# TensorE schedule around the layer boundaries of the two-layer GNN kernel: filler matmuls at the loop drains and the order of the first edge block's products

A Trainium2 kernel in raw Bass, reviewed for correctness before it was run.

## The reference

~~~python
import numpy as np
import jax
import jax.numpy as jnp
def _softmax(x, axis=-1):
    return jax.nn.softmax(x, axis=axis)
def _gelu(x):
    return jax.nn.gelu(x, approximate=True)
def _silu(x):
    return jax.nn.silu(x)
def _sigmoid(x):
    return jax.nn.sigmoid(x)
def _layernorm(x, axis=-1, eps=1e-05):
    m = jnp.mean(x, axis=axis, keepdims=True)
    v = jnp.var(x, axis=axis, keepdims=True)
    return (x - m) / jnp.sqrt(v + eps)
def _scatter_add(tgt, idx, src, axis=0):
    return tgt.at[idx].add(src)
def _segment_sum(src, seg, n):
    return jax.ops.segment_sum(src, seg, n)
kernel_name = 'mk_gnn_resnorm_d2_gnn_r32_7a5b5e'
def setup_inputs(seed: int=0):
    np.random.seed(seed)
    _w = jnp.asarray
    def _rec_inputs():
        import jax
        import jax.numpy as jnp
        _gk = jax.random.key(seed)
        x = -8.776e-05 + 1 * jax.random.normal(jax.random.fold_in(_gk, 1), (625, 256), jnp.float32)
        _s = jax.random.randint(jax.random.fold_in(_gk, 2), (10000,), 0, 625, jnp.int32)
        _d = jax.random.randint(jax.random.fold_in(_gk, 3), (10000,), 0, 625, jnp.int32)
        _loop = jnp.arange(625, dtype=jnp.int32)
        src = jnp.concatenate([_s, _d, _loop])
        dst = jnp.concatenate([_d, _s, _loop])
        _o = jnp.argsort(dst, stable=True)
        src = src[_o]
        dst = dst[_o]
        edge_attr_256 = -8.513e-05 + 0.999844 * jax.random.normal(jax.random.fold_in(_gk, 12), (20625, 256), jnp.float32)
        edge_attr_64 = 0.000312547 + 1.00004 * jax.random.normal(jax.random.fold_in(_gk, 13), (20625, 64), jnp.float32)
        return (x, src, dst, edge_attr_256, edge_attr_64)
    x, src, dst, edge_attr_256, edge_attr_64 = _rec_inputs()
    def _L0_gnn_setup():
        import jax, jax.numpy as jnp
        import numpy as np
        N_NODES = 625
        N_EDGES = 10000
        IN_F = 256
        OUT_F = 256
        EDGE_F = 256
        def _mlp2(x, W1, b1, W2, b2):
            return jax.nn.relu(x @ W1 + b1) @ W2 + b2
        key = jax.random.key(seed)
        ks = jax.random.split(key, 12)
        def lin(k, fan_in, shape):
            bound = 1.0 / np.sqrt(fan_in)
            return jax.random.uniform(k, shape, jnp.float32, -bound, bound)
        node_feat = jax.random.normal(ks[0], (N_NODES, IN_F), jnp.float32)
        edge_feat = jax.random.normal(ks[1], (N_EDGES, EDGE_F), jnp.float32)
        src = jax.random.randint(ks[2], (N_EDGES,), 0, N_NODES, jnp.int32)
        dst = jax.random.randint(ks[3], (N_EDGES,), 0, N_NODES, jnp.int32)
        We1 = lin(ks[4], EDGE_F, (EDGE_F, 2 * EDGE_F))
        be1 = lin(ks[5], EDGE_F, (2 * EDGE_F,))
        We2 = lin(ks[6], 2 * EDGE_F, (2 * EDGE_F, IN_F))
        be2 = lin(ks[7], 2 * EDGE_F, (IN_F,))
        Wn1 = lin(ks[8], IN_F, (IN_F, 2 * IN_F))
        bn1 = lin(ks[9], IN_F, (2 * IN_F,))
        Wn2 = lin(ks[10], 2 * IN_F, (2 * IN_F, OUT_F))
        bn2 = lin(ks[11], 2 * IN_F, (OUT_F,))
        eps = jnp.zeros((1,), jnp.float32)
        return {'node_feat': node_feat, 'edge_feat': edge_feat, 'src': src, 'dst': dst, 'We1': We1, 'be1': be1, 'We2': We2, 'be2': be2, 'Wn1': Wn1, 'bn1': bn1, 'Wn2': Wn2, 'bn2': bn2, 'eps': eps}
    _L0_gnn_all = _L0_gnn_setup()
    _L0_gnn_in = {k: v for k, v in _L0_gnn_all.items() if k in ('We1', 'be1', 'We2', 'be2', 'Wn1', 'bn1', 'Wn2', 'bn2', 'eps')}
    del _L0_gnn_all
    def _L1_gnn_setup():
        import jax, jax.numpy as jnp
        import numpy as np
        N, E, H, DE = (10000, 250000, 256, 64)
        EPS = 1e-05
        def _lin_init(k, fan_in, shape):
            s = 1.0 / np.sqrt(fan_in)
            return jax.random.uniform(k, shape, jnp.float32, -s, s)
        key = jax.random.key(seed)
        ks = jax.random.split(key, 12)
        x = jax.random.normal(ks[0], (N, H), jnp.float32)
        edge_index = jax.random.randint(ks[1], (2, E), 0, N)
        edge_attr = jax.random.normal(ks[2], (E, DE), jnp.float32)
        d_in = H + DE
        W1 = _lin_init(ks[3], d_in, (d_in, H))
        b1 = _lin_init(ks[4], d_in, (H,))
        W2 = _lin_init(ks[5], H, (H, H))
        b2 = _lin_init(ks[6], H, (H,))
        Wg = _lin_init(ks[7], d_in, (d_in, H))
        bg = _lin_init(ks[8], d_in, (H,))
        gamma = jnp.ones((H,), jnp.float32)
        beta = jnp.zeros((H,), jnp.float32)
        return {'x': x, 'edge_index': edge_index, 'edge_attr': edge_attr, 'W1': W1, 'b1': b1, 'W2': W2, 'b2': b2, 'Wg': Wg, 'bg': bg, 'gamma': gamma, 'beta': beta}
    _L1_gnn_all = _L1_gnn_setup()
    _L1_gnn_in = {k: v for k, v in _L1_gnn_all.items() if k in ('W1', 'b1', 'W2', 'b2', 'Wg', 'bg', 'gamma', 'beta')}
    del _L1_gnn_all
    return {'x': x, 'src': src, 'dst': dst, 'edge_attr_256': edge_attr_256, 'edge_attr_64': edge_attr_64, 'L0_gnn_We1': _L0_gnn_in['We1'], 'L0_gnn_be1': _L0_gnn_in['be1'], 'L0_gnn_We2': _L0_gnn_in['We2'], 'L0_gnn_be2': _L0_gnn_in['be2'], 'L0_gnn_Wn1': _L0_gnn_in['Wn1'], 'L0_gnn_bn1': _L0_gnn_in['bn1'], 'L0_gnn_Wn2': _L0_gnn_in['Wn2'], 'L0_gnn_bn2': _L0_gnn_in['bn2'], 'L0_gnn_eps': _L0_gnn_in['eps'], 'L1_gnn_W1': _L1_gnn_in['W1'], 'L1_gnn_b1': _L1_gnn_in['b1'], 'L1_gnn_W2': _L1_gnn_in['W2'], 'L1_gnn_b2': _L1_gnn_in['b2'], 'L1_gnn_Wg': _L1_gnn_in['Wg'], 'L1_gnn_bg': _L1_gnn_in['bg'], 'L1_gnn_gamma': _L1_gnn_in['gamma'], 'L1_gnn_beta': _L1_gnn_in['beta']}
def reference(x, src, dst, edge_attr_256, edge_attr_64, L0_gnn_We1, L0_gnn_be1, L0_gnn_We2, L0_gnn_be2, L0_gnn_Wn1, L0_gnn_bn1, L0_gnn_Wn2, L0_gnn_bn2, L0_gnn_eps, L1_gnn_W1, L1_gnn_b1, L1_gnn_W2, L1_gnn_b2, L1_gnn_Wg, L1_gnn_bg, L1_gnn_gamma, L1_gnn_beta):
    import jax
    import jax.numpy as jnp
    def _L0_gnn_ref(node_feat, edge_feat, src, dst, We1, be1, We2, be2, Wn1, bn1, Wn2, bn2, eps):
        import jax, jax.numpy as jnp
        import numpy as np
        N_NODES = 625
        N_EDGES = 10000
        IN_F = 256
        OUT_F = 256
        EDGE_F = 256
        def _mlp2(x, W1, b1, W2, b2):
            return jax.nn.relu(x @ W1 + b1) @ W2 + b2
        e = _mlp2(edge_feat, We1, be1, We2, be2)
        msg = jax.nn.relu(node_feat[src] + e)
        out_h = jax.ops.segment_sum(msg, dst, num_segments=N_NODES)
        out = _mlp2((1.0 + eps[0]) * node_feat + out_h, Wn1, bn1, Wn2, bn2)
        return out
    def _L1_gnn_ref(x, edge_index, edge_attr, W1, b1, W2, b2, Wg, bg, gamma, beta):
        import jax, jax.numpy as jnp
        import numpy as np
        N, E, H, DE = (10000, 250000, 256, 64)
        EPS = 1e-05
        def _lin_init(k, fan_in, shape):
            s = 1.0 / np.sqrt(fan_in)
            return jax.random.uniform(k, shape, jnp.float32, -s, s)
        src, dst = (edge_index[0], edge_index[1])
        ei = jnp.concatenate([x[src], edge_attr], axis=-1)
        core = jnp.maximum(ei @ W1 + b1, 0.0) @ W2 + b2
        gate = jax.nn.sigmoid(ei @ Wg + bg)
        msg = gate * core
        agg = jax.ops.segment_sum(msg, dst, num_segments=x.shape[0])
        out = agg + x
        mu = jnp.mean(out, axis=-1, keepdims=True)
        var = jnp.var(out, axis=-1, keepdims=True)
        out = (out - mu) * jax.lax.rsqrt(var + EPS) * gamma + beta
        return out
    edge_index = jnp.stack([src, dst])
    x = _layernorm(x + _L0_gnn_ref(x, edge_attr_256, src, dst, L0_gnn_We1, L0_gnn_be1, L0_gnn_We2, L0_gnn_be2, L0_gnn_Wn1, L0_gnn_bn1, L0_gnn_Wn2, L0_gnn_bn2, L0_gnn_eps), axis=-1)
    x = _layernorm(x + _L1_gnn_ref(x, edge_index, edge_attr_64, L1_gnn_W1, L1_gnn_b1, L1_gnn_W2, L1_gnn_b2, L1_gnn_Wg, L1_gnn_bg, L1_gnn_gamma, L1_gnn_beta), axis=-1)
    return x
_drawn_inputs = setup_inputs
def setup_inputs(seed=0):
    import zlib
    import numpy as np
    out = dict(_drawn_inputs(seed))
    spreads = {'L1_gnn_gamma': (1.0, 0.2), 'L1_gnn_beta': (0.0, 0.1)}
    factors = {'L0_gnn_be1': 5.742, 'L0_gnn_bn1': 8.0, 'L0_gnn_bn2': 8.0, 'L1_gnn_bg': 6.117}
    for name, (base, spread) in spreads.items():
        noise = np.random.default_rng([zlib.crc32(name.encode()), seed]).standard_normal(out[name].shape)
        drawn = base * np.exp(spread * noise) if base else spread * noise
        out[name] = jnp.asarray(drawn.astype(out[name].dtype))
    for name, factor in factors.items():
        out[name] = (out[name] * factor).astype(out[name].dtype)
    return out
~~~

## The kernel before

This version passed the check below.

Parts that the change does not touch are left out, as marked.

~~~python
from contextlib import ExitStack
import concourse.bass as bass
from concourse import mybir
F32 = mybir.dt.float32
F32R = mybir.dt.float32r
BF16 = mybir.dt.bfloat16
I32 = mybir.dt.int32
U32 = mybir.dt.uint32
ALU = mybir.AluOpType
ACT = mybir.ActivationFunctionType
AX = mybir.AxisListType
P = 128
NODES = 625
NT = 5
NP = NODES // NT
NHALF = (320, 305)
FIN_GROUPS = ((0, 3), (3, 5))
EDGES = 20625
BLK = 512
TPB = BLK // P
NBLK = -(-EDGES // BLK)
LAST_TILES = -(-(EDGES - (NBLK - 1) * BLK) // (2 * P)) * 2
TILES = (NBLK - 1) * TPB + LAST_TILES
FULL_TILES = EDGES // P
TAIL = EDGES - FULL_TILES * P
D = 256
KD = D // P
HID = 512
KH = HID // P
DE = 64
WIN = 64
NWIN = -(-NODES // WIN)
ACC = NODES + WIN - 1
LN_EPS = 1e-5
WARM_START, WARM_NODE, WARM_EDGE = 20, 12, 40
PAD_DST = -100000
LAG = 5
PAIRS = (NBLK - LAG) // 2 - 1
assert LAG + 2 * PAIRS == NBLK - 2 and 2 * DE == P and TPB == 4
def run_steps(eng, step, last, first=0, pairs=PAIRS):
    for b in range(first, LAG):
        step(b, b // 2, b % 2)
    with eng.Fori(0, pairs) as i:
        step(2 * i + LAG, i + LAG // 2, LAG % 2)
        step(2 * i + LAG + 1, i + (LAG + 1) // 2, (LAG + 1) % 2)
    for b in range(LAG + 2 * pairs, last + 1):
        step(b, b // 2, b % 2)
def at_least(b, k):
    return b >= k if isinstance(b, int) else True
def inside(b):
    return 0 <= b < NBLK if isinstance(b, int) else True
def tiles_of(b):
    return LAST_TILES if isinstance(b, int) and b == NBLK - 1 else TPB
def pairs_of(b):
    return tiles_of(b) // 2
def gnn_two_layers(nc, x, xT, src, dst, dst_first, efT, eaT, We1, be1, We2, be2, Wn1, bn1, Wn2, bn2, eps,
                   W1, b1, W2, b2, Wg, bg, gamma, beta, out):
    with ExitStack() as ctx:
        def sb(name, shape, dt=F32):
            return ctx.enter_context(nc.sbuf_tensor(name, shape, dt))
        def sem(name):
            return ctx.enter_context(nc.semaphore(name))
        def two(name):
            return [sem(name + "0"), sem(name + "1")]
        xtab = nc.dram_tensor("xtab", [NODES, D], F32, kind="Internal").ap()
        ptab = nc.dram_tensor("ptab", [NODES, 2 * D], F32, kind="Internal").ap()
        we1_raw = sb("we1_raw", [P, KD, HID])
        we2_raw = sb("we2_raw", [P, KH, D])
        w2_raw = sb("w2_raw", [P, KD, D])
        wp_raw = sb("wp_raw", [P, 2 * D])
        we1 = [sb(f"we1_{n}", [P, KD, HID], F32R) for n in "hl"]
        we2 = [sb(f"we2_{n}", [P, KH, D], F32R) for n in "hl"]
        w2 = [sb(f"w2_{n}", [P, KD, D], F32R) for n in "hl"]
        wp_hi = sb("wp_hi", [P, 2 * D], F32R)
        wp = sb("wp", [P, 2 * D], F32R)
        wx = sb("wx", [P, KD, 2 * D])
        wn1 = sb("wn1", [P, KD, HID])
        wn2 = sb("wn2", [P, KH, D])
        b2pad_raw = sb("b2pad_raw", [P, D])
        b2hi = sb("b2hi", [P, D], F32R)
        b2r = sb("b2r", [P, D], F32R)
        ones_r = sb("ones_r", [P, P], F32R)
        be1c = sb("be1c", [P, KH])
        bn1c = sb("bn1c", [P, KH])
        be2b = sb("be2b", [P, D])
        bn2b = sb("bn2b", [NP, D])
        bpb = sb("bpb", [NP, 2 * D])
        ones1 = sb("ones1", [1, P])
        ones_f = sb("ones_f", [P, P])
        gamma_b = sb("gamma_b", [P, D])
        beta_b = sb("beta_b", [P, D])
        epsp1 = sb("epsp1", [P, 1])
        ident = sb("ident", [P, P])
        xn = sb("xn", [NP, NT, D])
        acc = sb("acc", [P, KD, ACC])
        hT = sb("hT", [P, KD, NODES])
        yn = sb("yn", [NP, NT, D])
        xb2 = yn
        x1 = sb("x1", [NP, NT, D])
        stats = sb("stats", [NP, NT, 6])
        mv = sb("mv", [NP, NT, 2])
        sd = sb("sd", [NP, NT])
        rstd = sb("rstd", [NP, NT])
        shift = sb("shift", [NP, NT])
        ln_eps = sb("ln_eps", [NP, 1])
        table_in = sb("table_in", [1, 1])
        src_all = sb("src_all", [P, TILES], I32)
        src_slot = sb("src_slot", [P, 2, TPB], I32)
        turn = sb("turn", [1, 1])
        dst_i = sb("dst_i", [P, TILES], I32)
        dst_f = sb("dst_f", [P, TILES])
        dst_r = sb("dst_r", [P, TILES])
        first_i = sb("first_i", [1, NBLK], I32)
        first_f = sb("first_f", [1, NBLK])
        clamp = sb("clamp", [P, TILES])
# ... lines 116 to 132 left out
        bank = [ctx.enter_context(nc.psum_tensor(f"bank{i}", [P, 512], F32)) for i in range(8)]
# ... lines 134 to 139 left out
        L = [{n: sem(f"{n}_l{k}") for n in
              ("hi_done", "lo_done", "h_mm", "h_evac", "hl_done", "z_mm", "window_mm", "m_done", "mp0_done", "rest_done", "mp1_done", "mp2_done",
               "slot_done", "oh_done", "acc_done", "u_mm", "rh_done", "rl_done",
               "gate_in", "gate_done", "mp2_pool", "summed", "all_summed")} for k in range(2)]
        loaded = [two("loaded_l0_"), two("loaded_l1_")]
# ... lines 145 to 151 left out
        block = ctx.enter_context(nc.Block())
        def all_gathered(b, half):
            return 64 * half + 16 * tiles_of(b)
        node_starts = (0, NHALF[0])
        def rows(w, n):
            return w.rearrange("(k p) n -> p k n", p=P)
        @block.sync
        def _(sp):
            def load0(b, half, q):
                if at_least(b, 2):
                    sp.wait_ge(L[0]["lo_done"], b - 1)
                sp.dma_start(raw[:, q, :, 0:tiles_of(b) * P], efT[:, :, bass.ds(b * BLK, tiles_of(b) * P)]).then_inc(loaded[0][q], 16)
            def load1(b, half, q):
                if at_least(b, 2):
                    sp.wait_ge(L[1]["lo_done"], b - 1)
                else:
                    sp.wait_ge(L[0]["lo_done"], NBLK)
                sp.dma_start(raw[0:DE, q, 0, 0:tiles_of(b) * P], eaT[:, bass.ds(b * BLK, tiles_of(b) * P)]).then_inc(loaded[1][q], 16)
                sp.dma_start(raw[DE:P, q, 0, 0:tiles_of(b) * P], eaT[:, bass.ds(b * BLK, tiles_of(b) * P)]).then_inc(loaded[1][q], 16)
# ... lines 171 to 209 left out
        def _(pool):
# ... lines 211 to 213 left out
            def slots(k, b, q):
                nc.gpsimd.tensor_copy(src_slot[:, q, 0:tiles_of(b)], src_all[:, bass.ds(b * TPB, tiles_of(b))]).then_inc(L[k]["slot_done"], 1)
            def gather(k, b, half, q, table, width):
                if at_least(b, 2):
                    pool.wait_ge(L[k]["m_done" if k == 0 else "gate_in"], 2 * (b - 1))
                    if k == 1:
# ... lines 220 to 222 left out
                for t in range(tiles_of(b)):
# ... lines 224 to 226 left out
                    ).then_inc(gathered[k][q], 16)
                if at_least(b, 1):
                    pool.wait_ge(gathered[k][1 - q], 64 * (half + (q == 1)))
                if not isinstance(b, int) or b + 1 < NBLK:
                    slots(k, b + 1, 1 - q)
                else:
                    slots(k, 0, 1 - q)
            def lo(k, b, q, n):
                pool.wait_ge(L[k]["hi_done"], b + 1)
                if at_least(b, 2):
                    pool.wait_ge(L[k]["h_mm" if k == 0 else "u_mm"], (b - 1) * (KH if k == 0 else 2))
                elif k == 1:
                    pool.wait_ge(L[0]["h_mm"], NBLK * KH)
                e = tiles_of(b) * P
                nc.gpsimd.tensor_tensor(xl[:, q, 0:n, 0:e], raw[:, q, 0:n, 0:e], xh[:, q, 0:n, 0:e].bitcast(F32),
                                        ALU.subtract).then_inc(L[k]["lo_done"], 1)
            def step0(b, half, q):
                gather(0, b, half, q, xtab, D)
                if not isinstance(b, int) or b + 2 < NBLK:
                    lo(0, b + 2, q, KD)
            lo(0, 0, 0, KD)
# ... lines 248 to 260 left out
            def part2_last(b, q):
                pool.wait_ge(L[1]["mp1_done"], 2 * b + pairs_of(b))
                t = tiles_of(b) - 1
                nc.gpsimd.tensor_tensor(mp[2][:, q, t, :], mf[:, q, t, :], mp[1][:, q, t, :],
                                        ALU.subtract).then_inc(L[1]["mp2_pool"], 1)
            def step1(b, half, q):
                if not isinstance(b, int) or b + 1 < NBLK:
                    gather(1, b + 1, half + (q == 1), 1 - q, ptab, 2 * D)
                if inside(b - 2):
                    part2_last(b - 2, q)
                if not isinstance(b, int) or b + 1 < NBLK:
                    lo(1, b + 1, 1 - q, 1)
            pool.wait_ge(gathered[0][0], all_gathered(NBLK - 1, (NBLK - 1) // 2))
# ... lines 274 to 285 left out
        def _(act):
            def hi(k, b, half, q, n):
                act.wait_ge(loaded[k][q], (16 if k == 0 else 32) * (half + 1))
                if at_least(b, 2):
                    act.wait_ge(L[k]["h_mm" if k == 0 else "u_mm"], (b - 1) * (KH if k == 0 else 2))
                    act.wait_ge(L[k]["lo_done"], b - 1)
                elif k == 1:
                    act.wait_ge(L[0]["h_mm"], NBLK * KH)
                e = tiles_of(b) * P
                nc.scalar.activation(xh[:, q, 0:n, 0:e], raw[:, q, 0:n, 0:e], ACT.Copy).then_inc(L[k]["hi_done"], 1)
            hi(0, 0, 0, 0, KD)
            act.wait_ge(s_we1, 16)
# ... lines 298 to 305 left out
            def h_chunk(b, q, m):
                n = KH * b + m
                act.wait_ge(L[0]["h_mm"], n + 1)
                if at_least(b, 2):
                    act.wait_ge(L[0]["z_mm"], 2 * (b - 1))
                e = tiles_of(b) * P
                nc.scalar.activation(hh[:, q, m, 0:e], bank[m][:, 0:e], ACT.Relu, bias=be1c[:, m:m + 1])
                if m >= 2 or at_least(b, 1):
                    act.wait_ge(L[0]["hl_done"], n - 1)
                nc.scalar.activation(hf[:, m % 2, 0:e], bank[m][:, 0:e], ACT.Relu, bias=be1c[:, m:m + 1]).then_inc(L[0]["h_evac"], 1)
            def part0(k, b, q, c):
                tiles = slice(2 * c, 2 * c + 2)
                act.wait_ge(L[k]["m_done"], 2 * b + c + 1)
                if at_least(b, 2):
                    act.wait_ge(L[k]["summed"], b - 1)
                elif k == 1:
                    act.wait_ge(L[0]["summed"], NBLK)
                nc.scalar.activation(mp[0][:, q, tiles, :], mf[:, q, tiles, :],
                                     ACT.Relu if k == 0 else ACT.Copy).then_inc(L[k]["mp0_done"], 1)
            def part1(k, b, q, c):
                tiles = slice(2 * c, 2 * c + 2)
                act.wait_ge(L[k]["rest_done"], 2 * b + c + 1)
                nc.scalar.activation(mp[1][:, q, tiles, :], mf[:, q, tiles, :], ACT.Copy).then_inc(L[k]["mp1_done"], 1)
            def step0(b, half, q):
                second = inside(b - 2) and pairs_of(b - 2) == 2
                if second:
                    part0(0, b - 2, q, 1)
# ... lines 333 to 339 left out
                if inside(b - 1):
                    part0(0, b - 1, 1 - q, 0)
                if not isinstance(b, int) or b + 2 < NBLK:
                    hi(0, b + 2, half + 1, q, KD)
                if inside(b - 1):
                    part1(0, b - 1, 1 - q, 0)
# ... lines 346 to 376 left out
            def rh(b, q, k):
                act.wait_ge(L[1]["h_mm"], KD * b + k + 1)
                if at_least(b, 2):
                    act.wait_ge(L[1]["z_mm"], 2 * (b - 1))
                e = tiles_of(b) * P
                nc.scalar.activation(hh[:, q, k, 0:e], bank[k][:, 0:e], ACT.Relu).then_inc(L[1]["rh_done"], 1)
            def step1(b, half, q):
                if inside(b):
                    rh(b, q, 0)
                if inside(b - 2) and pairs_of(b - 2) == 2:
                    part1(1, b - 2, q, 1)
                if inside(b):
                    rh(b, q, 1)
                if inside(b - 1):
                    gates(b - 1, 1 - q)
                if not isinstance(b, int) or b + 1 < NBLK:
                    hi(1, b + 1, half + (q == 1), 1 - q, 1)
                if inside(b - 1):
                    part0(1, b - 1, 1 - q, 0)
                    if pairs_of(b - 1) == 2:
                        part0(1, b - 1, 1 - q, 1)
                    part1(1, b - 1, 1 - q, 0)
            run_steps(act, step1, NBLK + 1, pairs=PAIRS - 1)
            nc.scalar.activation(table_in[:, :], ln_eps[0:1, :], ACT.Sqrt)
            for n in range(2 * len(FIN_GROUPS)):
                first, end = FIN_GROUPS[n % len(FIN_GROUPS)]
                root(NT + n + 1, slice(first, end))
            for g, (first, end) in enumerate(FIN_GROUPS):
                act.wait_ge(shift_done, g + 1)
                for t in range(first, end):
                    nc.scalar.activation(yn[:, t, :], yn[:, t, :], ACT.Identity, bias=shift[:, t:t + 1],
                                         scale=rstd[:, t:t + 1]).then_inc(res_done, 1)
        @block.tensor
        def _(pe):
            def scatter(k, b, q, gen):
                S = L[k]
                pe.wait_ge(S["mp2_done"], 2 * b + pairs_of(b))
                if k == 1:
                    pe.wait_ge(S["mp2_pool"], b + 1)
                for w in range(NWIN if gen else 1):
                    n = NWIN * b + w if gen else b
                    u = w % 2 if gen else q
                    pe.wait_ge(S["oh_done"], n + 1)
                    if at_least(b, 2) or w >= 2 or (gen and at_least(b, 1)):
                        pe.wait_ge(S["acc_done"], n - 1)
                    for f in range(KD):
                        for t in range(tiles_of(b)):
                            for part, m in enumerate(mp):
                                mm = nc.tensor.matmul(bank[6 + u][:, f * WIN:(f + 1) * WIN], m[:, q, t, f * P:(f + 1) * P],
                                                      onehot[:, u, t, :], start=(t == 0 and part == 0),
                                                      stop=(t == tiles_of(b) - 1 and part == len(mp) - 1))
                    mm.then_inc(S["summed" if w == (NWIN - 1 if gen else 0) else "window_mm"], 1)
            def h_mm(b, q, chunks=range(KH)):
                pe.wait_ge(L[0]["hi_done"], b + 1)
                pe.wait_ge(L[0]["lo_done"], b + 1)
                e = tiles_of(b) * P
                for m in chunks:
                    if at_least(b, 1):
                        pe.wait_ge(L[0]["h_evac"], KH * (b - 1) + m + 1)
                    passes = [(k, w, v) for k in range(KD) for w, v in ((0, xh), (0, xl), (1, xh))]
                    for n, (k, w, v) in enumerate(passes):
                        mm = nc.tensor.matmul(bank[m][:, 0:e], we1[w][:, k, m * P:(m + 1) * P], v[:, q, k, 0:e],
                                              start=(n == 0), stop=(n == len(passes) - 1))
                    mm.then_inc(L[0]["h_mm"], 1)
            def z_mm(b, q):
                pe.wait_ge(L[0]["hl_done"], KH * (b + 1))
                for c in range(pairs_of(b)):
                    if at_least(b, 1):
                        pe.wait_ge(L[0]["m_done"], 2 * (b - 1) + c + 1)
                    for t in (2 * c, 2 * c + 1):
                        passes = [(k, w, v) for k in range(KH) for v, w in ((hh, 0), (hh, 1), (hl, 0))]
                        for n, (k, w, v) in enumerate(passes):
                            mm = nc.tensor.matmul(bank[4 + c][:, (t % 2) * D:(t % 2 + 1) * D], v[:, q, k, t * P:(t + 1) * P],
                                                  we2[w][:, k, :], start=(n == 0), stop=(n == len(passes) - 1))
                    mm.then_inc(L[0]["z_mm"], 1)
            def layer0(gen):
                def step(b, half, q):
                    if inside(b):
                        h_mm(b, q)
                    if inside(b - 1):
                        z_mm(b - 1, 1 - q)
                    if inside(b - 2):
                        scatter(0, b - 2, q, gen)
                run_steps(pe, step, NBLK + 1, first=1)
            def keep_warm(n, spare=bank[7]):
                for _ in range(n):
                    nc.tensor.matmul(spare[:, 0:P], ones_f[:, :], ones_f[:, :], start=True, stop=True)
            pe.wait_ge(prep, 1)
            keep_warm(WARM_START)
            pe.wait_ge(prep, 2)
            nc.tensor.matmul(bank[6][:, 0:NBLK], ones1[0:1, :], first_f[0:1, :], start=True, stop=True).then_inc(base_ps, 1)
            pe.wait_ge(hi_w, 1)
            pe.wait_ge(lo_w, 1)
            h_mm(0, 0, chunks=range(2))
            pe.wait_ge(prep, 8)
            nc.tensor.matmul(bank[7][:, 0:1], ones_f[:, :], off[:, :], start=True, stop=True).then_inc(off_ps, 1)
            h_mm(0, 0, chunks=range(2, KH))
            pe.wait_ge(flag_ready, 1)
            outside = pe.value_load(off_i[0:1, 0:1], min_val=0, max_val=1)
            pe.wait_ge(hi_w, 2)
            pe.wait_ge(lo_w, 2)
            with pe.If(outside < 1):
                layer0(False)
            with pe.Else():
                layer0(True)
            keep_warm(WARM_NODE, bank[0])
            pe.wait_ge(s_nodew, 16 * 10)
            for c in range(2):
                cols = slice(node_starts[c], node_starts[c] + NHALF[c])
                pe.wait_ge(h0_ready, c + 1)
                for m in range(KH):
                    if c == 1:
                        pe.wait_ge(r1_done, m + 1)
                    for k in range(KD):
                        mm = nc.tensor.matmul(bank[m][:, 0:NHALF[c]], wn1[:, k, m * P:(m + 1) * P], hT[:, k, cols],
                                              start=(k == 0), stop=(k == KD - 1))
                    mm.then_inc(n1_mm, 1)
            def n2(t):
                pe.wait_ge(r1_done, KH if (t + 1) * NP <= NHALF[0] else 2 * KH)
                if t >= 2:
                    pe.wait_ge(y_done, t - 1)
                for k in range(KH):
                    mm = nc.tensor.matmul(bank[4 + t % 2][0:NP, 0:D], r1T[:, k, t * NP:(t + 1) * NP], wn2[:, k, :],
                                          start=(k == 0), stop=(k == KH - 1))
                mm.then_inc(n2_mm, 1)
            def x1_t(t):
                pe.wait_ge(x1_done, t + 1)
                if t >= 2:
                    pe.wait_ge(xt_done, t - 1)
                for k in range(KD):
                    mm = nc.tensor.transpose(bank[t % 2][:, k * P:k * P + NP], x1[:, t, k * P:(k + 1) * P], ident[0:NP, 0:NP])
                mm.then_inc(xt_mm, 1)
            def node_products(t):
                pe.wait_ge(xt_done, t + 1)
                if t >= 2:
                    pe.wait_ge(p_done, t - 1)
                for k in range(KD):
                    mm = nc.tensor.matmul(bank[2 + t % 2][0:NP, :], acc[:, k, t * NP:(t + 1) * NP], wx[:, k, :],
                                          start=(k == 0), stop=(k == KD - 1))
                mm.then_inc(p_mm, 1)
            n2(0)
            n2(1)
            n2(2)
            x1_t(0)
            n2(3)
            x1_t(1)
            node_products(0)
            n2(4)
            x1_t(2)
            node_products(1)
            x1_t(3)
            node_products(2)
            x1_t(4)
            node_products(3)
            node_products(4)
            def th_mm(b, half, q):
                pe.wait_ge(gathered[1][q], all_gathered(b, half))
                e = tiles_of(b) * P
                for k in range(KD):
                    if at_least(b, 1):
                        pe.wait_ge(L[1]["rl_done"], KD * (b - 1) + k + 1)
                    for t in range(tiles_of(b)):
                        nc.tensor.matmul(bank[k][:, t * P:(t + 1) * P], xg[:, q, t, k * P:(k + 1) * P], ident[:, :],
                                         is_transpose=True, start=(t == 0), stop=False, skip_group_check=True)
                    if k == 0:
                        pe.wait_ge(L[1]["hi_done"], b + 1)
                        pe.wait_ge(L[1]["lo_done"], b + 1)
                    for n, v in enumerate((xh, xl)):
                        mm = nc.tensor.matmul(bank[k][:, 0:e], wp[:, k * P:(k + 1) * P], v[:, q, 0, 0:e],
                                              start=False, stop=(n == 1), skip_group_check=True)
                    mm.then_inc(L[1]["h_mm"], 1)
            def u_mm(b, q):
                for c in range(pairs_of(b)):
                    if at_least(b, 1):
                        pe.wait_ge(L[1]["gate_in"], 2 * (b - 1) + c + 1)
                    for t in (2 * c, 2 * c + 1):
                        for n, v in enumerate((xh, xl)):
                            mm = nc.tensor.matmul(bank[2 + c][:, (t % 2) * D:(t % 2 + 1) * D], v[:, q, 0, t * P:(t + 1) * P],
                                                  wp[:, D:2 * D], start=(n == 0), stop=(n == 1))
                    mm.then_inc(L[1]["u_mm"], 1)
            def c_tile(b, q, t):
                c = t // 2
                if t == 0:
                    pe.wait_ge(L[1]["rl_done"], KD * (b + 1))
                if t % 2 == 0 and at_least(b, 1):
                    pe.wait_ge(L[1]["m_done"], 2 * (b - 1) + c + 1)
                passes = [(ones_r[:, :], b2r[:, :])]
                passes += [(v[:, q, k, t * P:(t + 1) * P], w2[w][:, k, :]) for k in range(KD) for v, w in ((hh, 0), (hh, 1), (hl, 0))]
                for n, (lhs, rhs) in enumerate(passes):
                    mm = nc.tensor.matmul(bank[4 + c][:, (t % 2) * D:(t % 2 + 1) * D], lhs, rhs, start=(n == 0), stop=(n == len(passes) - 1))
                if t % 2:
                    mm.then_inc(L[1]["z_mm"], 1)
            def layer1(gen):
                def step(b, half, q):
                    if inside(b):
                        th_mm(b, half, q)
                        u_mm(b, q)
                    if inside(b - 1):
                        for t in range(tiles_of(b - 1)):
                            c_tile(b - 1, 1 - q, t)
                    if inside(b - 2):
                        scatter(1, b - 2, q, gen)
                run_steps(pe, step, NBLK + 1)
            pe.wait_ge(hi_w, 5)
            pe.wait_ge(lo_w, 5)
            keep_warm(WARM_EDGE)
            with pe.If(outside < 1):
                layer1(False)
            with pe.Else():
                layer1(True)
            pe.wait_ge(L[1]["all_summed"], 1)
            for t in range(NT):
                for k in range(KD):
                    mm = nc.tensor.transpose(bank[t][0:NP, k * P:(k + 1) * P], acc[:, k, t * NP:(t + 1) * NP], ident[:, :])
                mm.then_inc(fin_mm, 1)
        @block.vector
        def _(dve):
            nprep = [0]
            def p_step(ins):
                nprep[0] += 1
                ins.then_inc(prep, 1)
                dve.wait_ge(prep, nprep[0])
            nc.vector.memset(ones_f[:, :], 1.0)
            nc.vector.memset(ln_eps[:, :], LN_EPS)
            p_step(nc.vector.memset(ones1[:, :], 1.0))
            dve.wait_ge(hi_w, 1)
            nc.vector.tensor_tensor(we1[1][:, :, :], we1_raw[:, :, :],
                                    we1[0][:, :, :].bitcast(F32), ALU.subtract).then_inc(lo_w, 1)
            dve.wait_ge(s_idx, 32)
            p_step(nc.vector.tensor_copy(first_f[:, :], first_i[:, :]))
            p_step(nc.vector.tensor_copy(dst_f[:, :], dst_i[:, :]))
            dve.wait_ge(base_ps, 1)
            full = (NBLK - 1) * TPB
            nc.vector.tensor_tensor(dst_r[:, 0:full].rearrange("p (b t) -> p b t", t=TPB),
                                    dst_f[:, 0:full].rearrange("p (b t) -> p b t", t=TPB),
                                    bank[6][:, 0:NBLK - 1].rearrange("p (b o) -> p b o", o=1).broadcast_to([P, NBLK - 1, TPB]), ALU.subtract)
            p_step(nc.vector.tensor_tensor(dst_r[:, full:TILES], dst_f[:, full:TILES],
                                           bank[6][:, NBLK - 1:NBLK].broadcast_to([P, LAST_TILES]), ALU.subtract))
            p_step(nc.vector.tensor_scalar(clamp[:, :], dst_r[:, :], 0.0, float(WIN - 1), ALU.max, ALU.min))
            p_step(nc.vector.tensor_tensor(clamp[:, :], clamp[:, :], dst_r[:, :], ALU.not_equal))
            p_step(nc.vector.tensor_reduce(off[:, :], clamp[:, 0:FULL_TILES], AX.X, ALU.add))
            p_step(nc.vector.tensor_tensor(off[0:TAIL, :], off[0:TAIL, :], clamp[0:TAIL, FULL_TILES:FULL_TILES + 1], ALU.add))
            dve.wait_ge(s_x, 32)
            for t in range(NT):
                nc.vector.tensor_tensor(xb2[:, t, :], xn[:, t, :], be2b[0:NP, :], ALU.add).then_inc(xb2_ready, 1)
            dve.wait_ge(hi_w, 2)
            nc.vector.tensor_tensor(we2[1][:, :, :], we2_raw[:, :, :], we2[0][:, :, :].bitcast(F32), ALU.subtract).then_inc(lo_w, 1)
            def window_multiplied(S, b, gen, w):
                if w == (NWIN - 1 if gen else 0):
                    dve.wait_ge(S["summed"], b + 1)
                else:
                    dve.wait_ge(S["window_mm"], (NWIN - 1) * b + w + 1)
            def one_hot(k, b, q, gen, w=0):
                S = L[k]
                nt = tiles_of(b)
                u = w % 2 if gen else q
                if gen and w >= 2:
                    window_multiplied(S, b, gen, w - 2)
                elif gen and at_least(b, 1):
                    window_multiplied(S, b - 1, gen, NWIN - 2 + w)
                elif at_least(b, 2) and not gen:
                    window_multiplied(S, b - 2, gen, 0)
                which = dst_f if gen else dst_r
                nc.vector.tensor_tensor(
                    onehot[:, u, 0:nt, :],
                    iota[:, w * WIN:(w + 1) * WIN].rearrange("p (o w) -> p o w", o=1).broadcast_to([P, nt, WIN]),
                    which[:, bass.ds(b * TPB, nt)].rearrange("p (t o) -> p t o", o=1).broadcast_to([P, nt, WIN]),
                    ALU.is_equal).then_inc(S["oh_done"], 1)
            def add_window(k, b, q, gen, w=0):
                S = L[k]
                n = NWIN * b + w if gen else b
                u = w % 2 if gen else q
                window_multiplied(S, b, gen, w)
                if w >= 1 or at_least(b, 1):
                    dve.wait_ge(S["acc_done"], n)
                elif k == 0:
                    dve.wait_ge(acc_zero, 1)
                else:
                    dve.wait_ge(xt_done, NT)
                first = w * WIN if gen else dve.value_load(first_i[0:1, bass.ds(b, 1)], min_val=0, max_val=NODES - 1)
                width = min(WIN, ACC - w * WIN) if gen else WIN
                where = acc[:, :, first:first + width] if gen else acc[:, :, bass.ds(first, WIN)]
                nc.vector.tensor_tensor(
                    where, where, bank[6 + u][:, 0:KD * WIN].rearrange("p (f w) -> p f w", f=KD)[:, :, 0:width],
                    ALU.add).then_inc(S["acc_done"], 1)
            def scatter_all(k, b, q):
                for w in range(NWIN):
                    one_hot(k, b, q, True, w)
                    add_window(k, b, q, True, w)
            def hl_chunk(b, q, m):
                e = tiles_of(b) * P
                dve.wait_ge(L[0]["h_evac"], KH * b + m + 1)
                if at_least(b, 2):
                    dve.wait_ge(L[0]["z_mm"], 2 * (b - 1))
                nc.vector.tensor_tensor(hl[:, q, m, 0:e], hf[:, m % 2, 0:e], hh[:, q, m, 0:e].bitcast(F32), ALU.subtract).then_inc(L[0]["hl_done"], 1)
            def m0(b, half, q, c):
                dve.wait_ge(L[0]["z_mm"], 2 * b + c + 1)
                if c == 0:
                    dve.wait_ge(gathered[0][q], all_gathered(b, half))
                nc.vector.tensor_tensor(mf[:, q, 2 * c:2 * c + 2, :], bank[4 + c][:, :].rearrange("p (t d) -> p t d", t=2),
                                        xg[:, q, 2 * c:2 * c + 2, 0:D], ALU.add).then_inc(L[0]["m_done"], 1)
# ... lines 678 to 686 left out
            def part2(k, b, q, c):
                tiles = slice(2 * c, 2 * c + 2)
                dve.wait_ge(L[k]["mp1_done"], 2 * b + c + 1)
                if k == 1 and c == pairs_of(b) - 1:
                    tiles = slice(2 * c, 2 * c + 1)
                nc.vector.tensor_tensor(mp[2][:, q, tiles, :], mf[:, q, tiles, :], mp[1][:, q, tiles, :],
                                        ALU.subtract).then_inc(L[k]["mp2_done"], 1)
            def layer0(gen):
                def step(b, half, q):
                    second = inside(b - 2) and pairs_of(b - 2) == 2
                    if second:
                        rest(0, b - 2, q, 1)
                    if inside(b - 2) and not gen:
                        one_hot(0, b - 2, q, gen)
                    if inside(b):
# ... lines 702 to 707 left out
                    if inside(b - 1):
                        hb = half - (q == 0)
                        m0(b - 1, hb, 1 - q, 0)
                        rest(0, b - 1, 1 - q, 0)
# ... lines 712 to 774 left out
            for t in range(1, NT):
                products_out(t)
            def gate_sum(b, half, q, c):
                dve.wait_ge(L[1]["u_mm"], 2 * b + c + 1)
                if c == 0:
                    dve.wait_ge(gathered[1][q], all_gathered(b, half))
                nc.vector.tensor_tensor(gate[:, q, 2 * c:2 * c + 2, :], bank[2 + c][:, :].rearrange("p (t d) -> p t d", t=2),
                                        xg[:, q, 2 * c:2 * c + 2, D:2 * D], ALU.add).then_inc(L[1]["gate_in"], 1)
            def rl(b, q, k):
                dve.wait_ge(L[1]["rh_done"], KD * b + k + 1)
                if at_least(b, 2):
                    dve.wait_ge(L[1]["z_mm"], 2 * (b - 1))
                e = tiles_of(b) * P
                nc.vector.scalar_tensor_tensor(out=hl[:, q, k, 0:e], in0=bank[k][:, 0:e], scalar=0.0, in1=hh[:, q, k, 0:e].bitcast(F32),
                                               op0=ALU.max, op1=ALU.subtract).then_inc(L[1]["rl_done"], 1)
            def m1(b, q, c):
                dve.wait_ge(L[1]["z_mm"], 2 * b + c + 1)
                dve.wait_ge(L[1]["gate_done"], b + 1)
                if at_least(b, 2):
                    dve.wait_ge(L[1]["mp2_pool"], b - 1)
                nc.vector.tensor_tensor(mf[:, q, 2 * c:2 * c + 2, :], bank[4 + c][:, :].rearrange("p (t d) -> p t d", t=2),
                                        gate[:, q, 2 * c:2 * c + 2, :], ALU.mult).then_inc(L[1]["m_done"], 1)
            def layer1(gen):
                def step(b, half, q):
                    if inside(b):
                        rl(b, q, 0)
                    if inside(b - 2) and pairs_of(b - 2) == 2:
                        part2(1, b - 2, q, 1)
                    if inside(b):
                        rl(b, q, 1)
                        gate_sum(b, half, q, 0)
                        if pairs_of(b) == 2:
                            gate_sum(b, half, q, 1)
                    if inside(b - 1):
                        m1(b - 1, 1 - q, 0)
                        if pairs_of(b - 1) == 2:
                            m1(b - 1, 1 - q, 1)
                        if not gen:
                            one_hot(1, b - 1, 1 - q, gen)
                        rest(1, b - 1, 1 - q, 0)
                    if inside(b - 3) and not gen:
                        add_window(1, b - 3, 1 - q, gen)
                    if inside(b - 1):
                        if pairs_of(b - 1) == 2:
                            rest(1, b - 1, 1 - q, 1)
                        part2(1, b - 1, 1 - q, 0)
                    if inside(b - 2) and gen:
                        scatter_all(1, b - 2, q)
                run_steps(dve, step, NBLK + 2)
# ... lines 824 to 859 left out
def kernel(**inputs):
# ... lines 861 to 885 left out
    aps = [nc.dram_tensor(k, v.shape, mybir.dt.from_np(v.dtype), kind="ExternalInput").ap() for k, v in arrays.items()]
    aps.append(nc.dram_tensor("out_0", (NODES, D), F32, kind="ExternalOutput").ap())
# ... lines 888 to 891 left out
~~~

## The change

The change keeps TensorE busy where its pipeline would otherwise idle. Filler matmuls into `bank[0]` are added at the last step of each edge loop and before the final transposes, and the node-stage filler is trimmed from 12 to 10. For edge block 0 of layer 1 the gate product `u_mm` needs only the split edge attributes and `wp`, so it is issued ahead of `th_mm`, which must wait for the gathered rows of `ptab`. Explicit waits on `hi_done` and `lo_done` are added to `u_mm` for that block, because it no longer follows the waits inside `th_mm`.

~~~diff
--- before.py
+++ after.py
@@ -31,9 +31,9 @@
 WIN = 64
 NWIN = -(-NODES // WIN)
 ACC = NODES + WIN - 1
 LN_EPS = 1e-5
-WARM_START, WARM_NODE, WARM_EDGE = 20, 12, 40
+WARM_START, WARM_DRAIN, WARM_NODE, WARM_EDGE, WARM_SUMS = 20, 14, 10, 40, 6
 PAD_DST = -100000
 LAG = 5
 PAIRS = (NBLK - LAG) // 2 - 1
 assert LAG + 2 * PAIRS == NBLK - 2 and 2 * DE == P and TPB == 4
@@ -454,8 +454,10 @@
                     if inside(b):
                         h_mm(b, q)
                     if inside(b - 1):
                         z_mm(b - 1, 1 - q)
+                    if not inside(b - 1):
+                        keep_warm(WARM_DRAIN, bank[0])
                     if inside(b - 2):
                         scatter(0, b - 2, q, gen)
                 run_steps(pe, step, NBLK + 1, first=1)
             def keep_warm(n, spare=bank[7]):
@@ -545,8 +547,11 @@
                         mm = nc.tensor.matmul(bank[k][:, 0:e], wp[:, k * P:(k + 1) * P], v[:, q, 0, 0:e],
                                               start=False, stop=(n == 1), skip_group_check=True)
                     mm.then_inc(L[1]["h_mm"], 1)
             def u_mm(b, q):
+                if not at_least(b, 1):
+                    pe.wait_ge(L[1]["hi_done"], b + 1)
+                    pe.wait_ge(L[1]["lo_done"], b + 1)
                 for c in range(pairs_of(b)):
                     if at_least(b, 1):
                         pe.wait_ge(L[1]["gate_in"], 2 * (b - 1) + c + 1)
                     for t in (2 * c, 2 * c + 1):
@@ -567,14 +572,19 @@
                 if t % 2:
                     mm.then_inc(L[1]["z_mm"], 1)
             def layer1(gen):
                 def step(b, half, q):
-                    if inside(b):
+                    if not at_least(b, 1):
+                        u_mm(b, q)
+                        th_mm(b, half, q)
+                    elif inside(b):
                         th_mm(b, half, q)
                         u_mm(b, q)
                     if inside(b - 1):
                         for t in range(tiles_of(b - 1)):
                             c_tile(b - 1, 1 - q, t)
+                    if not inside(b - 1) and at_least(b, 1):
+                        keep_warm(WARM_DRAIN, bank[0])
                     if inside(b - 2):
                         scatter(1, b - 2, q, gen)
                 run_steps(pe, step, NBLK + 1)
             pe.wait_ge(hi_w, 5)
@@ -583,8 +593,9 @@
             with pe.If(outside < 1):
                 layer1(False)
             with pe.Else():
                 layer1(True)
+            keep_warm(WARM_SUMS, bank[0])
             pe.wait_ge(L[1]["all_summed"], 1)
             for t in range(NT):
                 for k in range(KD):
                     mm = nc.tensor.transpose(bank[t][0:NP, k * P:(k + 1) * P], acc[:, k, t * NP:(t + 1) * NP], ident[:, :])
~~~

## The check

The check is the build for the chip, then a run in the instruction-level simulator with its race detector on. The run must end, and the outputs must be finite and agree with the reference within bounds. The ways it can end:

A. it passes
B. a data race: two accesses to the same memory (SBUF, PSUM or DRAM) that nothing orders, a PSUM bank conflict among them
C. a semaphore race: a wait that different increments can meet, or an increment or clear that is not ordered with a wait and can change what the wait sees
D. deadlock or hang: instructions wait on each other for ever, whether the build finds the cycle, the simulator stops, or the run times out
E. NaN or inf turns up in an output or on the way
F. wrong values: finite, but they differ from the reference by more than the check allows
G. a read of memory that was never written or still holds another tile's data, or an access out of bounds
H. the build refuses the kernel: no space, an operand or instruction that the hardware rules do not allow, or a check of the builder such as low-precision accumulation
I. the chip stops the program with an error

## The review, before the run

**Filler at the layer 0 drain.** The loop visits b = 1 to NBLK+1 = 42, and a symbolic b counts as inside, so `if not inside(b - 1)` fires only at b = 42. The last readers of `bank[0]` are ACT's two `h_chunk` activations for block 40. At step 41, `z_mm(40)` waits for `hl_done` ≥ 4·41. DVE reaches that count only after `h_evac`, which follows both reads on ACT. Safe.

**Filler at the layer 1 drain.** `at_least(b, 1)` excludes b = 0, so again only b = 42 fires. `c_tile(40)` has waited for `rl_done` ≥ 82. DVE's `rl` read the bank itself and waited for `rh_done`, so both readers have finished. Safe.

**`WARM_SUMS`.** These writes to `bank[0]` come after the same point and before the final transposes on the same engine. `keep_warm` opens and closes each group, and `ones_f` stays constant. It is defined after `layer0` but before `layer0` is called. Safe.

**Deadlock and counts.** `u_mm(0)` waits for one `hi_done` and one `lo_done` of layer 1. `th_mm(0)` already needed both before its first `h_mm` increment, so no cycle is added. Block 0 still gives two `u_mm` and two `h_mm` increments. Steps 41 and 42 skip both branches.

**Waits that used `u_mm` as proof that `th_mm` had finished.** For block 0 this proof is gone.
- `hi(1, 2)` overwrites `xh[:, 0]` after `u_mm` ≥ 2. ACT runs `rh(1, q, 0)` first, which waits for `h_mm` ≥ 3, so `th_mm(0)` is finished.
- `lo(1, 2)` waits for `hi_done` ≥ 3 and inherits that order.
- `gather(1, 2)` waits for `gate_in` ≥ 2. DVE runs both `rl(0)` calls before `gate_sum(0)`, and they need `rh_done` and therefore `h_mm`. The gathered rows have been read.

**Banks 2 and 3 at the start of layer 1.** This place deserves the least trust. `node_products(t)` writes `bank[2 + t % 2]`, so t = 3 uses bank 3 and t = 4 uses bank 2. DVE's `products_out(t)` drains them. PE's last guard is `pe.wait_ge(p_done, t - 1)` at t = 4, which is `p_done` ≥ 3 and covers `products_out(0..2)` only. The reads by `products_out(3)` and `products_out(4)` may still be pending.

Before the change, `th_mm(0)` waited for `gathered[1][0]` before `u_mm(0)`. Those gathers read `ptab`, which depends on every `products_out`, so that wait also released both banks.

After the change, `u_mm(0)` writes banks 2 and 3 with `start=True` behind only these waits: `hi_w` ≥ 5, `lo_w` ≥ 5, `hi_done` ≥ 1 and `lo_done` ≥ 1. For b = 0 the `gate_in` wait is skipped, and no wait for `p_done` ≥ 5 was added.

The visible bodies do not close the gap. `hi(1, 0)` asks for the edge-attribute load and layer 0's `h_mm`. `lo(1, 0)` asks for `hi_done` and `h_mm`. `load1(0)` asks for layer 0's `lo_done`. DVE-side `lo_w` increments cannot come after the last `products_out`, since `gate_sum` and the layer 1 definitions follow directly.

The 40 matmuls of `WARM_EDGE` give time but no order. The Trainium skill's PSUM page says that TensorE and VectorE accesses to one bank and quadrant need a semaphore between them; here the bytes overlap too.

Only program order in omitted code could rescue this. SP might issue `load1(0)` after waiting on `p_done` for the table stores, or Pool might run `lo(1, 0)` after waiting for `ptab`. The first load and split are independent of `ptab`, so prefetching them is the natural arrangement. In that case nothing orders the two accesses.

**Data and numerics.** `xh`, `xl` and `wp` are ready at `u_mm(0)`. Operands, shapes, dtypes and accumulation order within each group are unchanged.

Chances: A 0.39, B 0.54, C 0.01, D 0.02, E 0.01, F 0.01, G 0.01, H 0.01, I 0.00.

Forecast: B

## The result

The version failed with a data race.

~~~text
PsumBankConflict: PSUM bank conflict (core 0): PE WRITE(bank2) and the earlier DVE READ(bank2) both use PSUM bank 2, partitions 0-31, and nothing orders them: the earlier instruction is DVE instruction #553 and engine PE is only synchronized with DVE instructions through #551. Two engines may not access one 2048-byte PSUM bank within the same 32-partition quadrant at the same time, reads included and whether or not their bytes overlap (here partitions 0-124 on DVE and 0-127 on PE): the bank is one single-ported RAM per partition and the hardware does not arbitrate. On trn2 the NEFF runs to completion and NRT reports TRAINIUM_NC_ERROR_TYPE_PSUM_COLLISION (NRT_EXEC_COMPLETED_WITH_ERR, code 1004), a colliding read can return corrupted data and a colliding Activation or DVE write is mostly dropped; measured for every pairing of a PE write, an Activation read or write and a DVE read or write in one block, clean across quadrants and across banks. Order the two with a semaphore wait, or put them on different banks. (neuron-cc's scheduler fences such pairs, in a pass concourse does not run; Tile serializes the accesses to each PSUM bank.)
Prior Instruction I-10764 : DVE TensorTensor wait:S[p_mm]>=5 out=[dt.float32@mf_gate_set+2048:[[4096, 125], [1, 512]]] in=[dt.float32@bank2_set:[[512, 125], [1, 512]], dt.float32@bpb_set:[[512, 125], [1, 512]]] op=AluOpType.add  update:S[p_done]++1
Current Instruction I-5718 :  PE Matmult wait:S[lo_done_l1]>=1 out=[dt.float32@bank2_set:[[512, 128], [1, 256]]] in=[dt.float32r@wp_set+256:[[512, 128], [1, 256]], dt.float32r@xh_set:[[2048, 128], [1, 128]]] start_tensor_calc=True stop_tensor_calc=False tile_size=(128, 128) tile_position=(0, 0) 
~~~

## The repair

A later version passed the same check. Against the failing version:

~~~diff
--- before.py
+++ after.py
@@ -545,18 +545,19 @@
                         pe.wait_ge(L[1]["lo_done"], b + 1)
                     for n, v in enumerate((xh, xl)):
                         mm = nc.tensor.matmul(bank[k][:, 0:e], wp[:, k * P:(k + 1) * P], v[:, q, 0, 0:e],
                                               start=False, stop=(n == 1), skip_group_check=True)
                     mm.then_inc(L[1]["h_mm"], 1)
             def u_mm(b, q):
                 if not at_least(b, 1):
                     pe.wait_ge(L[1]["hi_done"], b + 1)
                     pe.wait_ge(L[1]["lo_done"], b + 1)
+                    pe.wait_ge(p_done, NT)
                 for c in range(pairs_of(b)):
                     if at_least(b, 1):
                         pe.wait_ge(L[1]["gate_in"], 2 * (b - 1) + c + 1)
                     for t in (2 * c, 2 * c + 1):
                         for n, v in enumerate((xh, xl)):
                             mm = nc.tensor.matmul(bank[2 + c][:, (t % 2) * D:(t % 2 + 1) * D], v[:, q, 0, t * P:(t + 1) * P],
                                                   wp[:, D:2 * D], start=(n == 0), stop=(n == 1))
                     mm.then_inc(L[1]["u_mm"], 1)
             def c_tile(b, q, t):
~~~

## Why

**The fault.** In layer 1 the change puts `u_mm(b, q)` ahead of `th_mm(b, half, q)` for block 0, and gives `u_mm` waits only on `hi_done` and `lo_done`. Those cover its operands `xh` and `xl`. Nothing was added for its destination, `bank[2 + c]`, which is banks 2 and 3.

**Who held those banks.** `node_products(t)` writes `bank[2 + t % 2]` and increments `p_mm` once. The last two calls, t = 3 and t = 4, use banks 3 and 2. DVE's `products_out` reads each bank and increments `p_done`. PE's wait on `p_done` is `pe.wait_ge(p_done, t - 1)`. Its highest value, at t = 4, is 3, which covers t = 0, 1 and 2 and leaves the last two reads uncovered.

**The message.** The earlier instruction waits for `S[p_mm]>=5`, reads bank 2 over 125 partitions and updates `S[p_done]++1`. The fifth `p_mm` increment comes from `node_products(4)`, and 2 + 4 % 2 = 2, so it is the read for t = 4.

The current instruction waits for `S[lo_done_l1]>=1`, starts a group, writes the first 256 columns of bank 2 and reads `wp` from column 256 and the start of `xh`. That is the first matmul of `u_mm(0, 0)`, with c = 0 and t = 0.

PE is synchronized with DVE only through #551, while the read is #553. If each `products_out` issues one numbered DVE instruction, #551 is t = 2, which matches the count of 3. Its body is left out, so that match is an inference.

**Why the old order passed.** `th_mm(0)` begins with `pe.wait_ge(gathered[1][q], all_gathered(b, half))`, which is 64 for block 0. The gathers read `ptab`, the table of node products, so the wait stood behind every `products_out` as well. `u_mm(0)` inherited it by PE program order. The lines that order the table store before the gathers are left out; the earlier pass agrees with this reading.

The skipped `gate_in` wait for b = 0 is unchanged. Before the change it was harmless because `th_mm(0)` came first. `keep_warm(WARM_EDGE)` runs before the loop but carries no semaphore, so it gives delay and no order.

**The repair.** One line does it: `pe.wait_ge(p_done, NT)`, with NT = 5, inside the block 0 branch and before the loop over c. All five reads must have finished before the first write of `u_mm` to either bank. Bank 3, which the message does not name, had the same gap by the code and is covered too.

This cures the fault, because it adds a semaphore wait on the reader's own completion. It adds no cycle: the five `node_products` that feed `p_mm` stand earlier in PE's program.

**What has nothing to do with it.** The filler matmuls `WARM_DRAIN` and `WARM_SUMS`, and `WARM_NODE` going from 12 to 10, stay as they were in the passing repair. The `hi_done` and `lo_done` waits stay as well. The new order also stays, though it is what opened the gap: it needed the wait on `p_done` with it.

**What is not settled.** Which branch of `pe.If(outside < 1)` the run took is not shown. Restoring the old order of the two calls should also pass (not run).

## On a chip

Yes, if the two accesses meet in time: the Trainium skill's PSUM page says a TensorE write and a VectorE read in one bank and quadrant raise a collision error, the run finishes with status 1004, and the colliding read mostly returns wrong data. By the code the bytes overlap too, so a write that lands first would put gate products in place of the node products of nodes 500 to 624. Whether the timing would meet on a chip is not shown, since no chip run is given.

## The review in hindsight

The forecast was right, and the review named the pair of accesses the tool reported. The deciding step was the count: "PE's last guard is `pe.wait_ge(p_done, t - 1)` at t = 4, which is `p_done` ≥ 3 and covers `products_out(0..2)` only." It also asked what the old order had given for free, and found the wait on `gathered[1][0]`.

One argument was weaker than it was stated. "DVE-side `lo_w` increments cannot come after the last `products_out`, since `gate_sum` and the layer 1 definitions follow directly" treats definitions as if they closed the gap. They issue nothing, and instructions could still stand between them and the call of `layer1`. The tool's line that PE is synchronized only through #551 settles that no such wait helped.

## What to carry to other kernels

When a block of work moves ahead of another on the same engine, list every wait it used to inherit from the block it passed. Check those waits for the destination as well as for the operands: here the inputs were guarded and the PSUM banks were not. For a bank handed from one phase to the next, compare the highest count waited for with the number of reads; a rolling guard on two buffers, like this one, leaves the last two reads open unless a later wait covers them. Filler work that carries no semaphore gives another engine time, not order.
